# A change to a kernel

A Trainium2 kernel in raw Bass. Each change is traced through the code before it is run; then its result is given, and at the end why.

## The kernel

This version passes the check below. Parts that the changes do not touch are left out, as marked.

~~~python
import math
from contextlib import ExitStack
import concourse.bass as bass
from concourse import mybir
F32 = mybir.dt.float32
F32R = mybir.dt.float32r
BF16 = mybir.dt.bfloat16
ALU = mybir.AluOpType
ACT = mybir.ActivationFunctionType
AX = mybir.AxisListType
NB = 4
TOK = 256
CH = 2048
NI = 128
SC = 1.0 / float(128.0 ** 0.5)
# ... lines 16 to 26 left out
    def wait_ge(self, sem, value):
        if value > self.made.get(sem.name, 0):
            self.engine.wait_ge(sem, value)
            self.made[sem.name] = value
def f32(ap):
    return ap.bitcast(F32)
COLS = {}
def _cols():
    at = 0
# ... lines 36 to 56 left out
QSCALE = {18: 0.25, 21: 1.0 / 16.0, 24: 8.0 ** -0.5}
# ... lines 58 to 77 left out
def mm3(pe, o, wh, wl, xh, xl, first, last, skip=False):
    pe.matmul(o, wh, xh, start=first, stop=False, skip_group_check=skip)
    pe.matmul(o, wh, xl, start=False, stop=False, skip_group_check=skip)
    return pe.matmul(o, wl, xh, start=False, stop=last, skip_group_check=skip)
def ln_stats(dve, w, S, tag, k, src, scr, rms=False):
    st, mv, rs = scr["st"], scr["mv"], scr["rs"]
# ... lines 84 to 93 left out
def ln_rsqrt(pool, w, S, tag, k, scr, eps, neghalf, rms=False):
# ... lines 95 to 103 left out
def ln_norm(dve, w, S, tag, k, src, scr, rms=False):
# ... lines 105 to 114 left out
    return {"st": sb("bnst" + n, [128, 2, 6]), "mv": sb("bnmv" + n, [128, 2, 2]),
            "rs": sb("bnrs" + n, [128, 6]), "xn": sb("xn" + n, [128, 2, 256])}
# ... lines 117 to 156 left out
class Common:
    def __init__(self, nc, top, dram):
        self.nc, self.dram = nc, dram
        self.S = Sems(nc, top)
# ... lines 161 to 164 left out
        self.W, self.slot = {}, {}
# ... lines 166 to 179 left out
    def col(self, name, i, j=0, n=1):
        at = COLS[name, i][0] + j
        return self.cols[:, at:at + n]
def piece_sp(c, k):
    S, r, p = c.S, k % 4, PIECES[k]
# ... lines 185 to 190 left out
def piece_parts(c, k):
# ... lines 192 to 197 left out
    scale = (SC if chunk < 16 else QSCALE.get(chunk, 1.0)) if j == 0 else 1.0
    w = c.W[slot]
    return src, w[:, 512 * j:512 * j + 512], w[:, CH + 512 * j:CH + 512 * j + 512], scale
def piece_act(c, k):
    S, w = c.S, c.act_w
    src, hi, lo, scale = piece_parts(c, k)
# ... lines 204 to 214 left out
        c.act.activation(hi, src, ACT.Identity, scale=scale).then_inc(S["act_split"])
    else:
        c.act.copy(hi, src).then_inc(S["act_split"])
def piece_dve(c, k):
    S, w = c.S, c.dve_w
    src, hi, lo, scale = piece_parts(c, k)
# ... lines 221 to 235 left out
        self.sb = sb = c.tiles()
        self.hTh, self.hTl = sb("mhTh", [128, 2, 512], F32R), sb("mhTl", [128, 2, 512], F32R)
        self.G = sb("G", [128, 2, 512])
# ... lines 239 to 253 left out
    S, w = c.S, c.pe_w
# ... lines 255 to 264 left out
def mlp_ahead_dve(c, s, b, x):
    S, dve, w, m, scr = c.S, c.dve, c.dve_w, s.m, s.scr(c, b)
# ... lines 267 to 272 left out
    elif x == "scale":
        w.wait_ge(S["m_hT"], 4 * m + b + 1)
        for d in range(2):
            ps = s.M[b][:, d * 256:d * 256 + 256]
# ... lines 277 to 287 left out
    sp, w, S = c.sp, c.sp_w, c.S
# ... lines 289 to 298 left out
def mlp_pe(c, s, prev, nxt):
    S, pe, w, m = c.S, c.pe, c.pe_w, s.m
    ca, cb = 16 + {0: 0, 1: 3, 2: 6}[m], 16 + {0: 1, 1: 4, 2: 7}[m]
    def fc1(i):
        g, f = i // 8, i % 8
        W = c.W[s.wa]
# ... lines 305 to 319 left out
    def fc2(i):
        g, f = i // 8, i % 8
        W = c.W[s.wb]
# ... lines 323 to 360 left out
    S, act, w, m = c.S, c.act, c.act_w, s.m
# ... lines 362 to 381 left out
    S, dve, w, m = c.S, c.dve, c.dve_w, s.m
# ... lines 383 to 414 left out
    S, pool, w, m = c.S, c.pool, c.pool_w, s.m
# ... lines 416 to 443 left out
    S = c.S
# ... lines 445 to 466 left out
        self.OTh, self.OTl = sb("OTh", [128, 256], F32R), sb("OTl", [128, 256], F32R)
        self.nm, self.ls, self.rl = (sb(n, [128, 4, 2]) for n in ("nm", "ls", "rl"))
# ... lines 469 to 477 left out
    S, sp, w, dram = c.S, c.sp, c.sp_w, c.dram
# ... lines 479 to 495 left out
def attn_pe(c, s, nxt):
    S, pe, w = c.S, c.pe, c.pe_w
# ... lines 498 to 507 left out
    def queries_keys(i):
        a, b, h = dec(i)
        ch, p, o = 8 * a + h // 2, h // 2, (h % 2) * 128
        n, W = 4 * a + b, c.W[h // 2]
# ... lines 512 to 516 left out
        for d in range(2):
            at = d * 256 + o
            mm3(pe, s.QKB[:, 0:256], W[:, at:at + 128], W[:, CH + at:CH + at + 128],
                c.hTh[:, d, x], c.hTl[:, d, x], d == 0, d == 1)
        for d in range(2):
            at = 512 + d * 256 + o
# ... lines 523 to 525 left out
    def values(i):
        a, b, h = dec(i)
        p, t = h // 2, i % 2
        W = c.W[p]
        w.wait_ge(S["dve_split"], chunk_done(8 * a + p, 2))
        if t == 0:
            w.wait_ge(S["dve_v"], i // 2)
        for d in range(2):
            t0, at = b * 256 + t * 128, 1024 + d * 256
            m = mm3(pe, s.VB[:, t * 256:t * 256 + 256], c.CTh[:, d, t0:t0 + 128], c.CTl[:, d, t0:t0 + 128],
                    W[:, at:at + 256], W[:, CH + at:CH + at + 256], d == 0, d == 1)
        if t == 1:
            m.then_inc(S["pe_v"])
    def scores(i):
        j = i % 2
        w.wait_ge(S["dve_kl"], i + 1)
        w.wait_ge(S["pool_kcol"], i + 1)
        w.wait_ge(S["act_exp"], i)
        for t, bank in enumerate((s.S0, s.S1)):
            m = mm3(pe, bank[:, 0:258], s.QTh[:, j, t * 128:t * 128 + 128], s.QTl[:, j, t * 128:t * 128 + 128],
                    s.KT[:, j, 0, :], s.KT[:, j, 1, :], True, True)
        m.then_inc(S["pe_s"])
# ... lines 548 to 555 left out
    def attend(i):
        a, b, h = dec(i)
        j, o = (i // 2) % 2, (h % 2) * 128
        w.wait_ge(S["dve_pt"], i + 1)
        w.wait_ge(S["dve_v"], i // 2 + 1)
        w.wait_ge(S["dve_ot"], i)
        for k in range(2):
            m = mm3(pe, s.OTB[:, 0:256], s.Vh[:, j, k, o:o + 128], s.Vl[:, j, k, o:o + 128],
                    s.PTh[:, k, :], s.PTl[:, k, :], k == 0, k == 1)
        m.then_inc(S["pe_o"])
    def project(i):
        a, b, h = dec(i)
        n, p = i // 16, h // 2
        W, o = c.W[p], 1536 + (h % 2) * 256
        w.wait_ge(S["dve_ot"], i + 1)
        w.wait_ge(S["dve_split"], chunk_done(8 * a + p, 3))
        if h == 0:
            w.wait_ge(S["dve_x"], n)
        for t in range(2):
            m = mm3(pe, s.accB[:, t * 256:t * 256 + 256], s.OTh[:, t * 128:t * 128 + 128],
                    s.OTl[:, t * 128:t * 128 + 128], W[:, o:o + 256], W[:, CH + o:CH + o + 256],
                    h == 0 and t == 0, False, skip=True)
        m.then_inc(S["pe_w"])
# ... lines 579 to 594 left out
    def value_biases(a):
# ... lines 596 to 599 left out
        for h in range(16):
            W, o = c.W[h // 2], 1536 + (h % 2) * 256
# ... lines 602 to 637 left out
def attn_act(c, s, nxt):
    S, act, w = c.S, c.act, c.act_w
# ... lines 640 to 652 left out
    def exps(i):
        r = i % 4
        w.wait_ge(S["pe_pT"], i - 2)
        w.wait_ge(S["dve_rl"], i - 3)
        for t, bank in enumerate((s.S0, s.S1)):
            w.wait_ge(S["dve_max"], 2 * i + t + 1)
            m = act.activation(s.E[:, i % 3, t, 0:257], bank[:, 0:257], ACT.Exp, bias=s.nm[:, r, t:t + 1],
                               accum_out=s.ls[:, r, t:t + 1])
        m.then_inc(S["act_exp"])
    def values(i):
        w.wait_ge(S["pe_v"], i // 2 + 1)
        w.wait_ge(S["pe_o"], i - 3)
        act.copy(s.Vh[:, (i // 2) % 2], s.VB[:]).then_inc(S["act_v"])
# ... lines 666 to 713 left out
def attn_dve(c, s, nxt):
    S, dve, w = c.S, c.dve, c.dve_w
# ... lines 716 to 718 left out
    def stats(n):
# ... lines 720 to 724 left out
    def norm(n):
# ... lines 726 to 739 left out
    def maxima(i):
        r = i % 4
        w.wait_ge(S["pe_s"], i + 1)
        w.wait_ge(S["act_exp"], i - 3)
        for t, bank in enumerate((s.S0, s.S1)):
            dve.tensor_reduce(s.nm[:, r, t:t + 1], bank[:, 0:257], AX.X, ALU.max, negate=True
                              ).then_inc(S["dve_max"])
# ... lines 747 to 755 left out
    def values(i):
        j = (i // 2) % 2
        w.wait_ge(S["act_v"], i // 2 + 1)
        dve.tensor_tensor(s.Vl[:, j], s.VB[:].rearrange("p (a b) -> p a b", a=2), f32(s.Vh[:, j]),
                          ALU.subtract).then_inc(S["dve_v"])
# ... lines 761 to 852 left out
    S, pool, w = c.S, c.pool, c.pool_w
# ... lines 854 to 898 left out
def attn_end(c, w):
    S = c.S
# ... lines 901 to 903 left out
    w.wait_ge(S["dve_split"], 92)
    w.wait_ge(S["dve_x"], 8)
# ... lines 906 to 927 stand in the diff
        self.nh, self.d, self.nkv = nh, d, nkv = {1: (16, 16, 16), 2: (16, 16, 16), 3: (32, 8, 8)}[l]
# ... lines 929 to 938 stand in the diff
        self.ch = 16 + {1: 2, 2: 5, 3: 8}[l]
# ... lines 940 to 948 stand in the diff
    def take_batch(self, j):
        self.main = self.main if self.Q else self.c_tiles()
        sb = self.main
        if j < self.NR:
            self.Q[j] = sb("Q", [128, self.P, 256], F32R)
            self.K[j] = sb("K", [128, self.KP, self.NK], F32R)
        self.V[j] = sb("V", [128, self.nkt, self.nkv, 32])
    def take_first(self, c):
# ... lines 957 to 964 stand in the diff
        else:
            self.mask = c.dram[f"mask{self.l}"]
            self.mraw = sb("mraw", [128, 2, 256], self.mask.dtype)
# ... lines 968 to 978 stand in the diff
        self.rows = sb("rows", [128, 2, 128], F32R)
        if self.l == 3:
            self.Em = sb("Em", [128, 4, 256], BF16)
        if self.l == 3:
            self.identR = sb("identR", [128, 128], F32R)
        sb = self.rest
        self.OS = sb("OS", [128, 2, self.nh // 4, 256])
        self.On = sb("On", [128, 2, 256])
        self.rl = sb("rl", [128, 2, self.nh])
        self.OTh, self.OTl = sb("OTh", [128, 2, 256], F32R), sb("OTl", [128, 2, 256], F32R)
        if self.l == 3:
            self.gam, self.bet = sb("gam", [128, 256]), sb("bet", [128, 256])
            self.Yo = sb("Yo", [128, 2, 2, 256])
    def all(self, n):
# ... lines 993 to 1020 stand in the diff
    S = c.S
    w.wait_ge(S["dma_hq"], 64 * 4 * l)
# ... lines 1023 to 1027 left out
def heads_ones(c, s, j):
    pool = c.pool
    if j < s.NR:
        if s.l != 3:
            pool.memset(f32(s.Q[j][:]), 1.0)
        pool.memset(f32(s.K[j][:]), 1.0)
# ... lines 1034 to 1067 stand in the diff
    def slot_free():
        w.wait_ge(S["ones"], ONES[l] + min(b, s.NR - 1) + 1)
        if b >= s.NR:
            w.wait_ge(S["t_st"], s.o["st"] + (b - s.NR + 1) * s.nh * s.units)
    def spread(P, rows, dst, n, sem):
        for y in range(2):
            at = slice(64 * y + n, 64 * y + n + 3 * d - 2, 3)
            src = P[64 * y:64 * y + 64] if rows == 128 else P[0:64, 0, :]
            sp.dma_start(f32(dst[at]), f32(src)).then_inc(S[sem], 16)
    if x == "mask" and l == 3:
        if b >= 2:
            w.wait_ge(S["t_mx"], s.mx((b - 1) * s.nh))
            w.wait_ge(S["mask_low"], b - 1)
        sp.dma_start(s.M3[:, j], dram["mask3"][b].rearrange("(t p) s -> p t s", p=128)).then_inc(S[f"ld_m3{j}"], 16)
        sp.dma_start(s.MT[:, j], dram["mask3t"][b].rearrange("(s p) t -> p s t", p=128)).then_inc(S[f"ld_mt{j}"], 16)
    elif x == "mask":
        if b >= 2:
            w.wait_ge(S["mask_row"], s.pk(b) - 1)
# ... lines 1086 to 1092 left out
    elif x == "mask_out":
        w.wait_ge(S["mask_row"], s.pk(b) + 1)
        slot_free()
        for y in range(2):
            at = 64 * y + 3 * d
            sp.dma_start(f32(s.K[r][at:at + 1]), f32(s.mrow[0:s.KP, j, :])).then_inc(S[f"dma_mask{j}"], 16)
    elif x == "q_out":
        slot_free()
        w.wait_ge(S["hq"], s.pk(b) + 1)
        spread(s.qh, 128, s.Q[r], 0, "dma_hq")
        spread(s.qh, 128, s.Q[r], 1, "dma_hq")
        w.wait_ge(S["lq"], s.pk(b) + 1)
        spread(s.ql, 128, s.Q[r], 2, "dma_lq")
    elif x == "k_out":
        slot_free()
        rows, K = 64 if l == 3 else 128, s.K[r][:, :, 0:256]
        w.wait_ge(S["hk"], s.pk(b) + 1)
        spread(s.kh, rows, K, 0, "dma_hk")
# ... lines 1111 to 1117 stand in the diff
        spread(s.xh, 128, K, 0, "dma_hx")
        spread(s.xh, 128, K, 2, "dma_hx")
        w.wait_ge(S["lx"], b + 1)
        spread(s.xl, 128, K, 1, "dma_lx")
def heads_prep_pe(c, s, b, x):
    S, pe, w, l, W, ps = c.S, c.pe, c.pe_w, s.l, s.W, s.PB
    hTh, hTl, ctx = c.hTh[:, :, 0:256], c.hTl[:, :, 0:256], slice(b * 256, b * 256 + 256)
# ... lines 1125 to 1172 stand in the diff
    def high(name, idx, bias, P, rows, n):
        w.wait_ge(S["p" + name], idx + 1)
        w.wait_ge(S["dve_split"], STAGED[l])
        w.wait_ge(S["dma_h" + name], 64 * idx)
        for m in range(n):
            z = act.activation(P[0:rows, m, :], s.PB[0:rows, m * 256:m * 256 + 256], ACT.Identity, bias=bias(m))
        z.then_inc(S["h" + name])
    def tokens_free():
        if b == 0:
            w.wait_ge(S["m_f1"], 16 * (l - 1) + 8)
        else:
            w.wait_ge(S["pq"], s.pk(b))
# ... lines 1185 to 1205 stand in the diff
    j, Xb, hTh, hTl = b % 2, c.X[:, 2 * b:2 * b + 2, :], c.hTh[:, :, 0:256], c.hTl[:, :, 0:256]
    def low(name, idx, bias, H, L, rows, n):
# ... lines 1208 to 1213 left out
    def values(half):
        r, wd = b % s.NV, s.nkv * d
        w.wait_ge(S["ld_vb"], 16 * l)
        w.wait_ge(S["ones"], ONES[l] + min(b, s.NV - 1) + 1)
        if b >= s.NV:
            w.wait_ge(S["t_pv"], s.o["pv"] + (b - s.NV + 1) * (nh // 4))
        for t in range(2):
            z = dve.tensor_tensor(s.V[r][:, 2 * half + t, :, 0:d],
                                  s.PB[:, t * 256:t * 256 + wd].rearrange("p (h d) -> p h d", d=d),
                                  s.vb[:, 0:wd].rearrange("p (h d) -> p h d", d=d), ALU.add)
        z.then_inc(S[f"v{half}"])
    if x == "maskparts":
        w.wait_ge(S[f"ld_mt{j}"], 16 * (b // 2 + 1))
        if b >= 2:
            w.wait_ge(S["t_st"], s.o["st"] + (b - 1) * nh)
        raw = s.MT[:, j].rearrange("p a b -> p (a b)")
        dve.tensor_scalar(s.MTh[:, j, :], raw, BIG, None, ALU.max).then_inc(S["mask_high"])
        w.wait_ge(S["mask_high"], b + 1)
        dve.scalar_tensor_tensor(out=s.MTl[:, j, :], in0=raw, scalar=BIG, in1=f32(s.MTh[:, j, :]), op0=ALU.max,
                                 op1=ALU.subtract).then_inc(S["mask_low"])
# ... lines 1234 to 1236 left out
    elif x == "norm":
        ln_norm(dve, w, S, "ln", 12 + b, Xb, c.scr)
    elif x == "scale":
        w.wait_ge(S["h_T"], b + 1)
        for e in range(2):
# ... lines 1242 to 1264 stand in the diff
    S, pool, w, l, j = c.S, c.pool, c.pool_w, s.l, b % 2
    if x == "maskrow":
# ... lines 1267 to 1271 left out
            w.wait_ge(S[f"dma_mask{j}"], 32 * (2 * (l - 1) + b // 2))
        pool.tensor_scalar(s.mrow[:, j, 0:256], s.mraw[:, j, :], 0.0, BIG, ALU.is_equal, ALU.mult
# ... lines 1274 to 1280 stand in the diff
            w.wait_ge(S["h_T"], s.pk(b) + 1)
        w.wait_ge(S["ld_ob"], 16 * l)
        for t in range(2):
            z = pool.tensor_tensor(s.Y[:, 2 * b + t, :], c.X[:, 2 * b + t, :], s.ob[:], ALU.add)
        z.then_inc(S["h_xb"])
def heads_post_pe(c, s, b, x):
    S, pe, w, l, W = c.S, c.pe, c.pe_w, s.l, s.W
    nh, j = s.nh, b % 2
    if x[:2] == "po":
        q = int(x[2:])
        t, u = q // (nh // 16), q % (nh // 16)
        w.wait_ge(S["t_os"], s.o["os"] + (b + 1) * (nh // 4))
        if q == 0:
            w.wait_ge(S["h_y"], s.pk(b))
            w.wait_ge(S["m_x"], 4 * l)
        w.wait_ge(S["h_on"], s.po(b, q))
        for g in range(4):
            z = pe.transpose(s.MB[:, g * 128:g * 128 + 128], s.OS[:, j, 4 * u + g, t * 128:t * 128 + 128], c.ident[:])
        z.then_inc(S["h_po"])
# ... lines 1300 to 1315 stand in the diff
        w.wait_ge(S["h_onT"], s.pk(b) + 1)
        w.wait_ge(S["h_c"], s.pk(b))
        c.act.copy(s.OTh[:], s.MB[:]).then_inc(S["h_oth"])
def heads_post_dve(c, s, b, x):
    S, dve, w, d, nh = c.S, c.dve, c.dve_w, s.d, s.nh
    if x[:2] == "on" and x != "onT":
# ... lines 1322 to 1324 left out
        rl = s.rl[:, t, 16 * u:16 * u + 16]
        w.wait_ge(S["h_po"], s.po(b, q) + 1)
        w.wait_ge(S["h_onT"], s.pk(b))
        dve.reciprocal(rl, v[:, :, d]).then_inc(S["h_rl"])
        w.wait_ge(S["h_rl"], s.po(b, q) + 1)
        dve.tensor_tensor(s.On[:, t, 16 * d * u:16 * d * u + 16 * d].rearrange("p (h d) -> p h d", d=d),
                          v[:, :, 0:d], rl.unsqueeze(2).broadcast_to([128, 16, d]), ALU.mult).then_inc(S["h_on"])
    elif x == "otl":
        w.wait_ge(S["h_oth"], s.pk(b) + 1)
# ... lines 1334 to 1348 left out
    S, pool, w = c.S, c.pool, c.pool_w
# ... lines 1350 to 1362 left out
def heads_sp(c, s):
    S, sp, w, dram, l = c.S, c.sp, c.sp_w, c.dram, s.l
    mlp_end(c, w, l - 1)
# ... lines 1366 to 1376 stand in the diff
                         ).then_inc(S[f"st_out{b % 2}"], 16)
    if l == 3:
        w.wait_ge(S["st_out0"], 32)
        w.wait_ge(S["st_out1"], 32)
def heads_pe(c, s, nxt):
    S, pe, w, l = c.S, c.pe, c.pe_w, s.l
    nh, nkt = s.nh, s.nkt
    def ready(b):
        for x in "qk":
            w.wait_ge(S["dma_h" + x], 64 * (s.pk(b) + 1))
            w.wait_ge(S["dma_l" + x], 32 * (s.pk(b) + 1))
        if l == 2:
            w.wait_ge(S["dma_hx"], 64 * (b + 1))
# ... lines 1390 to 1436 stand in the diff
        if l == 2:
            w.wait_ge(S["v1"], b + 1)
        w.wait_ge(S["t_ex"], s.o["ex"] + (i0 + 4) * s.units)
# ... lines 1440 to 1486 stand in the diff
        if b >= 2:
            w.wait_ge(S["h_po"], s.po(b - 1, 0))
        act.copy(s.OS[:, j, g, :], s.OB[:, 0:256]).then_inc(S["t_os"])
    def maxima_rows(g):
# ... lines 1491 to 1493 left out
        act.copy(s.rows[0:4 * s.G, g % 2, :], s.RB[0:4 * s.G, 0:128]).then_inc(S["t_rows"])
    mlp_end(c, w, l - 1)
# ... lines 1496 to 1537 stand in the diff
                dve.tensor_tensor_reduce(out=s.Em[:, (2 * i + e) % 4], in0=s.SB[y][:, e * 256:e * 256 + 256],
# ... lines 1539 to 1561 stand in the diff
        n, nm, np = s.o["g"] + g + 1, s.nm[:, g % 4].rearrange("p (q y) t -> p y q t", y=2), s.np[:, g % 2]
        w.wait_ge(S["t_mx"], s.mx((g + 1) * s.G))
        w.wait_ge(S["t_rT"], n - 2)
        pool.tensor_copy(np[:, :, 0], nm).then_inc(S["t_nh"])
        w.wait_ge(S["t_nh"], n)
        pool.tensor_tensor(np[:, :, 1], nm, f32(np[:, :, 0]), ALU.subtract).then_inc(S["t_np"])
    def maxima_rows(g):
        b, pair, n = g * s.G // s.nh, g * s.G % s.nh // 2, s.G // 2
        w.wait_ge(S["t_rows"], s.o["g"] + g + 1)
        for y in range(2):
            at = 64 * y + s.R
            pool.dma_start(f32(s.Q[b % s.NR][at:at + 2, pair:pair + n, :]),
# ... lines 1574 to 1593 stand in the diff
    dram = {"x": x_in, "ctx": ctx_in, "mask1": mask1, "mask2": mask2, "mask3": mask3, "mask3t": mask3t, "wts": wts,
            "cols": cols_in, "rows": rows_in, "ident": ident_in, "out": out}
    with ExitStack() as top:
        c = Common(nc, top, dram)
        S, sb = c.S, c.tiles()
        c.X = sb("X", [128, NB * 2, 256])
# ... lines 1600 to 1603 left out
        c.units = sb("units", [128, 256], BF16)
        c.hTh, c.hTl = sb("hTh", [128, 2, 512], F32R), sb("hTl", [128, 2, 512], F32R)
        c.scr = ln_scratch(sb, "")
        c.CTh, c.CTl = sb("CTh", [128, 2, NB * TOK], F32R), sb("CTl", [128, 2, NB * TOK], F32R)
# ... lines 1608 to 1659 left out
def layouts(i):
    import numpy as np
    A = {n: np.asarray(v) for n, v in i.items()}
# ... lines 1663 to 1665 left out
    for a in (1, 2):
        wq, wk, wv, wo = (A[f"L0_xattn_{n}{a}"] for n in ("wq", "wk", "wv", "wo"))
        for p in range(8):
            parts = [dt(w[:, 256 * p:256 * p + 256]).reshape(128, 512) for w in (wq, wk, wv)]
# ... lines 1670 to 1690 left out
    last = [dt(w).reshape(128, -1) for w in (
# ... lines 1692 to 1718 left out
    ctx = np.ascontiguousarray(A["ctx_2048"].reshape(1024, 256).T)
# ... lines 1720 to 1740 left out
~~~

## The check

Each version is built for the chip and then run in the instruction-level simulator with its race detector on. The run must end, and the outputs must be finite and agree with the reference within bounds. A version can fail by a data race, a semaphore race, a deadlock, NaN or inf, wrong values, a read of memory that it has not written, or a refusal by the build. The simulator fills memory that was never written with NaN and refuses most reads of bytes that still belong to an earlier tile. The race detector takes semaphore waits and drains, with what follows from them, as order. Queue order serves between TensorE's matmuls and transposes, except in the row-tile case below; on another engine it does not order a compute instruction's write after an earlier compute instruction's read, whatever the distance. It also counts as data races, when nothing orders them, two engines on one PSUM bank and 32-partition quadrant, reads included; two matmuls from different row tiles of one tiling mode into one bank and quadrant; and two Pool instructions in which different Q7 cores both read or both write the same 16 partitions, the cores being counted from each operand's start partition. A wait on an engine's compute instruction covers its earlier compute instructions. Most reads of SBUF or PSUM bytes last written under another tensor's name are refused, padding included.

## Change 1, to the kernel above

~~~diff
--- before.py
+++ after.py
@@ -906,22 +906,35 @@
     w.wait_ge(S["pool_p"], NI)
 RING = {1: (3, 3), 2: (2, 2), 3: (2, 2)}
 GROUP = {1: 4, 2: 2, 3: 4}
-DELAY = {1: 6, 2: 4, 3: 5}
+TURN = {1: 2, 2: 3, 3: 2}
+LAG = {1: 13, 2: 17, 3: 13}
+KEPT = {1: 8, 2: 6, 3: 8}
 TILE_COUNTS = {"s": (64, 128, 128), "mx": (64, 128, 256), "st": (64, 128, 128), "ex": (64, 128, 128),
                "pv": (16, 16, 32), "os": (16, 16, 32), "g": (16, 32, 32)}
-IN_MLP = {1: {0: ["mask"], 4: ["maskrow"], 6: ["k"], 7: ["v0", "k_out", "mask_out"], 8: ["stats"], 9: ["norm"],
-              10: ["turn", "scale"], 11: ["parts"], 12: ["q"], 13: ["q_out"]},
-          2: {0: ["mask"], 4: ["maskrow"], 6: ["k"], 7: ["v0", "k_out", "mask_out"], 9: ["turn", "parts"], 10: ["q"],
-              11: ["q_out", "k1"], 12: ["k1_out", "v1"]},
-          3: {3: ["mask"], 6: ["k"], 7: ["v0", "k_out"], 8: ["maskparts"], 9: ["turn", "parts"], 10: ["q"],
-              11: ["q_out"]}}
-IN_LAYER = {1: {0: ["mask", "k", "stats"], 1: ["v0", "k_out", "norm", "maskrow"], 2: ["turn", "scale"],
-                3: ["parts", "mask_out"], 4: ["q"], 5: ["q_out"]},
-            2: {0: ["mask", "turn", "parts"], 1: ["q", "maskrow"], 2: ["k"], 3: ["k1"],
-                4: ["q_out", "k_out", "k1_out", "mask_out"], 5: ["v0"], 6: ["v1"]},
-            3: {0: ["mask", "turn", "parts"], 1: ["q"], 2: ["k"], 6: ["q_out", "k_out", "v0"], 8: ["maskparts"]}}
-NEXT_NORMS = {0: [(0, "stats")], 1: [(0, "norm")], 2: [(0, "turn"), (0, "scale")], 3: [(0, "parts")],
-              4: [(1, "stats")], 5: [(1, "norm")], 6: [(1, "turn"), (1, "scale")], 7: [(1, "parts")]}
+IN_MLP = {1: {0: ["mask"], 4: ["maskrow"], 6: ["k0", "k1", "kh", "kl"], 7: ["v0", "v1", "va", "k_out", "mask_out"],
+              8: ["stats"], 9: ["norm"], 10: ["turn", "scale"], 11: ["th", "tl"], 12: ["q0", "q1", "qh", "ql"],
+              13: ["q_out"]},
+          2: {0: ["mask"], 4: ["maskrow"], 6: ["k0", "k1", "kh", "kl"], 7: ["v0", "v1", "va", "k_out", "mask_out"],
+              9: ["turn", "th", "tl"], 10: ["q0", "q1", "qh", "ql"], 11: ["q_out", "x0", "x1", "xh", "xl"],
+              12: ["x_out", "v2", "v3", "vb"]},
+          3: {3: ["mask"], 6: ["k0", "kh", "kl"], 7: ["v0", "v1", "va", "k_out"], 8: ["maskparts"],
+              9: ["turn", "th", "tl"], 10: ["q0", "q1", "qh", "ql"], 11: ["q_out"]}}
+IN_LAYER = {1: {0: ["mask", "k0", "stats"], 1: ["k1", "kh"], 2: ["kl", "norm"], 3: ["k_out", "maskrow"],
+                4: ["turn", "scale", "mask_out"], 5: ["v0", "th"], 6: ["v1", "va", "tl"], 8: ["q0"], 9: ["q1", "qh"],
+                10: ["ql"], 11: ["q_out"]},
+            2: {0: ["mask", "turn", "th"], 1: ["tl", "maskrow"], 3: ["q0"], 4: ["q1", "qh"], 5: ["ql"], 7: ["k0"],
+                8: ["k1", "kh"], 9: ["kl"], 11: ["x0"], 12: ["x1", "xh"], 13: ["xl"],
+                15: ["v0", "mask_out", "q_out", "k_out", "x_out"], 16: ["v1", "va"], 19: ["v2"], 20: ["v3", "vb"]},
+            3: {0: ["mask", "turn", "th"], 1: ["tl"], 3: ["q0"], 4: ["q1", "qh"], 5: ["ql"], 7: ["k0", "kh"],
+                8: ["kl"], 11: ["v0"], 12: ["v1", "va", "q_out", "k_out"], 16: ["maskparts"]}}
+HELD = {1: ("kvtq", "ktvq"), 2: ("kvtqxw", "tqkxvw"), 3: ("kvtq", "tqkv")}
+POSTS = {1: [["po0", "on0"], ["po1", "on1"], ["onT", "oth"], ["otl"], ["c0"], ["c1", "y"]],
+         2: [["po0", "on0"], [], ["po1", "on1"], [], ["onT", "oth"], ["otl"], [], ["c0"], ["c1", "y"]],
+         3: [["po0", "on0"], ["po1", "on1"], ["po2", "on2"], ["po3", "on3"], ["onT", "oth"], ["otl"], ["c0"],
+             ["c1", "y"], ["fstats"], ["fnorm"]]}
+POSTS_MLP = [["po0", "on0"], ["po1", "on1"], ["onT", "oth", "otl"], ["c0", "c1", "y"]]
+NEXT_NORMS = {0: [(0, "stats")], 1: [(0, "norm")], 3: [(0, "turn"), (0, "scale")], 5: [(0, "parts")],
+              7: [(1, "stats")], 8: [(1, "norm")], 10: [(1, "turn"), (1, "scale")], 12: [(1, "parts")]}
 class Heads:
     def __init__(self, c, l, sl, n_x, Y):
         self.l, self.W, self.n_x, self.Y = l, c.W[sl], n_x, Y
@@ -929,10 +942,12 @@
         self.nkt = nkt = 4 if l == 2 else 2
         self.NK = 128 * nkt
         self.units = nkt // 2
-        self.G, self.D = GROUP[l], DELAY[l]
+        self.G, self.L = GROUP[l], LAG[l]
         self.NR, self.NV = RING[l]
         self.P, self.KP = nh // 2, nkv if l == 3 else nkv // 2
         self.N = NB * self.P
+        self.TB = 2 * self.P * self.units
+        self.T = NB * self.TB
         self.R = 3 * d + (0 if l == 3 else 1)
         self.rep, self.rp = nh // nkv, 2 if l == 3 else 1
         self.nm_t = 2 if l != 3 else 1
@@ -940,9 +955,6 @@
         self.o = {n: sum(k[:l - 1]) for n, k in TILE_COUNTS.items()}
         self.SB, self.STB, self.OB, self.MB, self.RB, self.PB = c.B[1:3], c.B[3:5], c.B[0], c.B[5], c.B[6], c.B[7]
         self.n_po = 2 * (nh // 16)
-        self.posts = [[f"po{q}", f"on{q}"] for q in range(self.n_po)] + [["onT", "oth", "otl"], ["c", "y"]]
-        if l == 3:
-            self.posts += [["fstats"], ["fnorm"]]
         self.qh, self.ql, self.kh, self.kl = (c.stage[:, n, :].bitcast(F32R).rearrange("p (a b) -> p a b", a=2)
                                               for n in range(4))
         self.Q, self.K, self.V = {}, {}, {}
@@ -957,8 +969,6 @@
         self.c_tiles = c.tiles
         self.rest = sb = c.tiles()
         self.take_batch(0)
-        self.vb, self.ob = sb("vb", [128, 256]), sb("ob", [128, 256])
-        self.qbs = sb("qbs", [128, 2])
         if self.l == 3:
             self.M3, self.MT = sb("M3", [128, 2, 2, 256]), sb("MT", [128, 2, 2, 256])
             self.MTh, self.MTl = sb("MTh", [128, 2, 512], F32R), sb("MTl", [128, 2, 512], F32R)
@@ -968,11 +978,13 @@
             self.mrow = sb("mrow", [128, 2, self.NK], F32R)
         if self.l == 2:
             self.xh, self.xl = sb("xh", [128, 2, 256], F32R), sb("xl", [128, 2, 256], F32R)
+        self.vb, self.ob = sb("vb", [128, 256]), sb("ob", [128, 256])
+        self.qbs = sb("qbs", [128, 2])
     def take_rest(self, c):
         for j in range(1, max(self.NR, self.NV)):
             self.take_batch(j)
         sb = self.main
-        self.NPT = 6
+        self.NPT = KEPT[self.l]
         self.PT = [sb("PT", [128, self.nkt, 256]) for _ in range(self.NPT)]
         self.nm = sb("nm", [128, 4, self.G, 2])
         self.np = sb("np", [128, 2, 2, 2, self.G // 2, 2], F32R)
@@ -993,28 +1005,31 @@
         return TILE_COUNTS[n][self.l - 1]
     def during(self, i):
         return IN_MLP[self.l].get(i, ())
-    def preps(self, p):
-        b = p // self.P + 1
-        return (b, IN_LAYER[self.l].get(p % self.P, ())) if 0 < b < NB else (0, ())
-    def norms(self, p):
-        return NEXT_NORMS.get(p - 3 * self.P, ()) if self.l < 3 else ()
-    def posts_at(self, p):
-        b, k = (p - self.D - 1) // self.P - 1, (p - self.D - 1) % self.P
-        return (b, self.posts[k]) if 0 <= b < (NB if self.l == 3 else 3) and k < len(self.posts) else (0, ())
+    def preps(self, n):
+        b = n // self.TB + 1
+        return (b, IN_LAYER[self.l].get(n % self.TB, ())) if 0 < b < NB else (0, ())
+    def norms(self, n):
+        return NEXT_NORMS.get(n - 3 * self.TB, ()) if self.l < 3 else ()
+    def posts_at(self, n):
+        b, k = divmod(n - self.L - 3 - (self.nkt + 1) // 2, self.TB)
+        return (b - 1, POSTS[self.l][k]) if 0 < b < (NB + 1 if self.l == 3 else 4) and k < len(POSTS[self.l]) else (0, ())
     def post_at(self, i):
-        return self.posts[i] if i < len(self.posts) else ()
+        return POSTS_MLP[i] if i < len(POSTS_MLP) else ()
     def steps(self):
-        return self.N + self.D + 2 + (len(self.posts) if self.l == 3 else 0)
+        return self.T + self.L + 3 + self.nkt + (len(POSTS[3]) if self.l == 3 else 0)
+    def unit(self, n):
+        return n // 2 // self.units, n // 2 % self.units, n % 2
     def pk(self, b):
         return 4 * (self.l - 1) + b
     def po(self, b, q):
         return {1: 0, 2: 8, 3: 16}[self.l] + b * self.n_po + q
-    def turns_at(self, p):
-        last = 2 * p - self.G
-        return [last // self.G] if last >= 0 and last % self.G == 0 and p <= self.N else []
-    def attends_at(self, p):
-        v = p - self.D - 1
-        return [v // 2] if 0 <= v < self.N and v % 2 == 1 else []
+    def turns_at(self, n):
+        g, r = divmod(n - TURN[self.l] + 1, self.G * self.units)
+        return [g - 1] if r == 0 and 0 < g <= 2 * self.N // self.G else []
+    def attends_at(self, n):
+        g, k = divmod(n - self.L - 1, 4 * self.units)
+        half = self.nkt // 2
+        return [(g - 1, half * k + e) for e in range(half)] if 0 < g <= self.N // 2 and k < 2 else []
     def mx(self, i):
         return self.o["mx"] + i * (1 if self.l == 1 else 2)
 def spread_done(c, w, l):
@@ -1034,34 +1049,26 @@
     pool.memset(s.V[j][:], 1.0).then_inc(c.S["ones"])
 def prep_bank_free(s, w, S, b, x):
     l, k = s.l, s.pk(b)
-    if b == 0 or l == 1:
-        if x == "k" and b == 0:
-            w.wait_ge(S["m_hf"], 4 * (l - 1) + 4)
-        elif x == "k":
-            w.wait_ge(S["lq"], k)
-        elif x == "v0":
-            w.wait_ge(S["lk"], k + 1)
-        elif x == "turn":
-            w.wait_ge(S["v0"], k + 1)
-        elif x == "k1":
-            w.wait_ge(S["lq"], k + 1)
-        elif x == "v1":
-            w.wait_ge(S["lx"], 1)
+    order = HELD[l][min(b, 1)]
+    if x != order[0]:
+        before = order[order.index(x) - 1]
+    elif b:
+        before, k, b = HELD[l][min(b - 1, 1)][-1], k - 1, b - 1
     else:
-        if x == "turn" and l == 2:
-            w.wait_ge(S["v1"], b)
-        elif x == "turn" and b == 1:
-            w.wait_ge(S["lq"], k)
-        elif x == "turn":
-            w.wait_ge(S["v0"], k)
-        elif x == "k":
-            w.wait_ge(S["lq"], k + 1)
-        elif x == "k1" or x == "v0" and l == 3:
-            w.wait_ge(S["lk"], k + 1)
-        elif x == "v0":
-            w.wait_ge(S["lx"], b + 1)
-        elif x == "v1":
-            w.wait_ge(S["v0"], k + 1)
+        w.wait_ge(S["m_hf"], 4 * (l - 1) + 4)
+        return
+    if before == "t" and l == 1:
+        w.wait_ge(S["h_hf"], b + 1)
+    elif before == "t":
+        w.wait_ge(S["h_lo"], k + 1)
+    elif before == "v":
+        w.wait_ge(S["v0"], k + 1)
+    elif before == "w":
+        w.wait_ge(S["v1"], b + 1)
+    elif before == "x":
+        w.wait_ge(S["lx"], b + 1)
+    else:
+        w.wait_ge(S["l" + before], k + 1)
 def heads_prep_sp(c, s, b, x):
     S, sp, w, dram, l = c.S, c.sp, c.sp_w, c.dram, s.l
     j, r, d = b % 2, b % s.NR, s.d
@@ -1111,7 +1118,7 @@
         spread(s.kh, rows, K, 2, "dma_hk")
         w.wait_ge(S["lk"], s.pk(b) + 1)
         spread(s.kl, rows, K, 1, "dma_lk")
-    elif x == "k1_out":
+    elif x == "x_out":
         slot_free()
         K = s.K[r][:, :, 256:512]
         w.wait_ge(S["hx"], b + 1)
@@ -1125,48 +1132,61 @@
     def weights():
         for j in range(3 if l == 3 else 4):
             w.wait_ge(S["dve_split"], chunk_done(s.ch, j))
-    def project(at, rh, rl, n):
-        for m in range(n):
-            for e in range(2):
-                o = at(m, e)
-                z = mm3(pe, ps[:, m * 256:m * 256 + 256], W[:, o:o + 128], W[:, CH + o:CH + o + 128],
-                        rh[:, e, :], rl[:, e, :], e == 0, e == 1)
+    def project(at, rh, rl, m):
+        for e in range(2):
+            o = at(m, e)
+            z = mm3(pe, ps[:, m * 256:m * 256 + 256], W[:, o:o + 128], W[:, CH + o:CH + o + 128],
+                    rh[:, e, :], rl[:, e, :], e == 0, e == 1)
         return z
     def k_at(m, e):
         return 512 + e * 256 + m * 128 if l != 3 else 1024 + e * 64
-    def values(lh, ll, t0):
+    def values(lh, ll, t0, t):
         wd = s.nkv * s.d
-        for t in range(2):
-            for e in range(2):
-                o = 1024 + e * 256 if l != 3 else 1152 + e * 64
-                k = slice(t0 + t * 128, t0 + t * 128 + 128)
-                z = mm3(pe, ps[:, t * 256:t * 256 + wd], lh[:, e, k], ll[:, e, k], W[:, o:o + wd],
-                        W[:, CH + o:CH + o + wd], e == 0, e == 1)
+        for e in range(2):
+            o = 1024 + e * 256 if l != 3 else 1152 + e * 64
+            k = slice(t0 + t * 128, t0 + t * 128 + 128)
+            z = mm3(pe, ps[:, t * 256:t * 256 + wd], lh[:, e, k], ll[:, e, k], W[:, o:o + wd],
+                    W[:, CH + o:CH + o + wd], e == 0, e == 1)
         return z
-    if x in ("turn", "q", "k", "v0", "k1", "v1"):
-        prep_bank_free(s, w, S, b, x)
     if x == "turn":
+        prep_bank_free(s, w, S, b, "t")
         if l == 1:
             w.wait_ge(S["ln_xn"], 13 + b)
             turn4(pe, ps, c.scr["xn"], c.ident).then_inc(S["h_T"])
         else:
             w.wait_ge(S[s.n_x[0]], s.n_x[1] + b)
             turn4(pe, ps, c.X[:, 2 * b:2 * b + 2, :], c.ident).then_inc(S["h_T"])
-    elif x == "q":
+    elif x in ("q0", "q1"):
         weights()
+        prep_bank_free(s, w, S, b, "q")
         w.wait_ge(S["h_lo"], s.pk(b) + 1)
-        project(lambda m, e: e * 256 + m * 128, hTh, hTl, 2).then_inc(S["pq"])
-    elif x == "k":
+        z = project(lambda m, e: e * 256 + m * 128, hTh, hTl, int(x[1]))
+        if x == "q1":
+            z.then_inc(S["pq"])
+    elif x in ("k0", "k1"):
         weights()
-        project(k_at, c.CTh[:, :, ctx], c.CTl[:, :, ctx], s.nm_t).then_inc(S["pk"])
-    elif x == "v0":
-        values(c.CTh, c.CTl, b * 256).then_inc(S["pe_v0"])
-    elif x == "k1":
+        prep_bank_free(s, w, S, b, "k")
+        z = project(k_at, c.CTh[:, :, ctx], c.CTl[:, :, ctx], int(x[1]))
+        if x == "k1" or l == 3:
+            z.then_inc(S["pk"])
+    elif x in ("v0", "v1"):
+        weights()
+        prep_bank_free(s, w, S, b, "v")
+        z = values(c.CTh, c.CTl, b * 256, int(x[1]))
+        if x == "v1":
+            z.then_inc(S["pe_v0"])
+    elif x in ("x0", "x1"):
+        prep_bank_free(s, w, S, b, "x")
         w.wait_ge(S["h_lo"], s.pk(b) + 1)
-        project(k_at, hTh, hTl, 2).then_inc(S["px"])
-    elif x == "v1":
+        z = project(k_at, hTh, hTl, int(x[1]))
+        if x == "x1":
+            z.then_inc(S["px"])
+    elif x in ("v2", "v3"):
+        prep_bank_free(s, w, S, b, "w")
         w.wait_ge(S["h_lo"], s.pk(b) + 1)
-        values(hTh, hTl, 0).then_inc(S["pe_v1"])
+        z = values(hTh, hTl, 0, int(x[1]) - 2)
+        if x == "v3":
+            z.then_inc(S["pe_v1"])
 def heads_prep_act(c, s, b, x):
     S, act, w, l = c.S, c.act, c.act_w, s.l
     hTh = c.hTh[:, :, 0:256]
@@ -1185,21 +1205,21 @@
             if l == 2:
                 w.wait_ge(S["px"], b)
                 w.wait_ge(S["pe_v1"], b)
-    if x == "parts" and l == 1:
+    if x == "th" and l == 1:
         w.wait_ge(S["h_hf"], b + 1)
         tokens_free()
         act.copy(hTh, c.scr["xn"][:]).then_inc(S["h_hi"])
-    elif x == "parts":
+    elif x == "th":
         w.wait_ge(S["h_T"], s.pk(b) + 1)
         tokens_free()
         act.copy(hTh, s.PB[:].rearrange("p (a b) -> p a b", a=2)).then_inc(S["h_hi"])
-    elif x == "q":
+    elif x == "qh":
         w.wait_ge(S["qbs"], l)
         high("q", s.pk(b), lambda m: s.qbs[:, m:m + 1], s.qh, 128, 2)
-    elif x == "k":
+    elif x == "kh":
         rows = 64 if l == 3 else 128
         high("k", s.pk(b), lambda m: c.col("kb", l, m)[0:rows], s.kh, rows, s.nm_t)
-    elif x == "k1":
+    elif x == "xh":
         high("x", b, lambda m: c.col("kb", l, m), s.xh, 128, 2)
 def heads_prep_dve(c, s, b, x):
     S, dve, w, l, d, nh = c.S, c.dve, c.dve_w, s.l, s.d, s.nh
@@ -1242,23 +1262,23 @@
             z = dve.tensor_scalar(c.scr["xn"][:, e, :], s.PB[:, e * 256:e * 256 + 256], c.col("l_s", 1, e),
                                   c.col("l_o", 1, e), ALU.mult, ALU.add)
         z.then_inc(S["h_hf"])
-    elif x == "parts":
+    elif x == "tl":
         w.wait_ge(S["h_hi"], s.pk(b) + 1)
         src = c.scr["xn"][:] if l == 1 else s.PB[:].rearrange("p (a b) -> p a b", a=2)
         dve.tensor_tensor(hTl, src, f32(hTh), ALU.subtract).then_inc(S["h_lo"])
-    elif x == "q":
+    elif x == "ql":
         low("q", s.pk(b), lambda m: s.qbs[:, m:m + 1], s.qh, s.ql, 128, 2)
-    elif x == "k":
+    elif x == "kl":
         rows = 64 if l == 3 else 128
         if b == 0:
             dve.tensor_scalar(s.qbs[:], c.col("qb", l, 0, 2), QSCALE[s.ch], None, ALU.mult).then_inc(S["qbs"])
         low("k", s.pk(b), lambda m: c.col("kb", l, m)[0:rows], s.kh, s.kl, rows, s.nm_t)
-    elif x == "k1":
+    elif x == "xl":
         low("x", b, lambda m: c.col("kb", l, m), s.xh, s.xl, 128, 2)
-    elif x == "v0":
+    elif x == "va":
         w.wait_ge(S["pe_v0"], s.pk(b) + 1)
         values(0)
-    elif x == "v1":
+    elif x == "vb":
         w.wait_ge(S["pe_v1"], b + 1)
         values(1)
 def heads_prep_pool(c, s, b, x):
@@ -1274,7 +1294,7 @@
                            ).then_inc(S["mask_row"])
     elif x == "stats":
         ln_rsqrt(pool, w, S, "ln", 12 + b, c.scr, 1e-5, c.neghalf)
-    elif x == "parts":
+    elif x == "th":
         if l == 1:
             w.wait_ge(S["ln_xn"], 13 + b)
         else:
@@ -1300,16 +1320,16 @@
     elif x == "onT":
         w.wait_ge(S["h_on"], s.po(b + 1, 0))
         turn4(pe, s.MB, s.On, c.ident).then_inc(S["h_onT"])
-    elif x == "c":
+    elif x in ("c0", "c1"):
+        t = int(x[1])
         w.wait_ge(S["h_otl"], s.pk(b) + 1)
         oo = 1536 if l != 3 else 512
-        for t in range(2):
-            for e in range(2):
-                o = oo + e * 256
-                z = mm3(pe, s.MB[:, t * 256:t * 256 + 256], s.OTh[:, e, t * 128:t * 128 + 128],
-                        s.OTl[:, e, t * 128:t * 128 + 128], W[:, o:o + 256], W[:, CH + o:CH + o + 256],
-                        e == 0, e == 1)
-        z.then_inc(S["h_c"])
+        for e in range(2):
+            o = oo + e * 256
+            z = mm3(pe, s.MB[:, t * 256:t * 256 + 256], s.OTh[:, e, t * 128:t * 128 + 128],
+                    s.OTl[:, e, t * 128:t * 128 + 128], W[:, o:o + 256], W[:, CH + o:CH + o + 256], e == 0, e == 1)
+        if t == 1:
+            z.then_inc(S["h_c"])
 def heads_post_act(c, s, b, x):
     S, w = c.S, c.act_w
     if x == "oth":
@@ -1366,11 +1386,11 @@
     if l == 3:
         sp.dma_start(s.gam[:], dram["rows"][ROWS["gamma"]]).then_inc(S["ld_gam"], 16)
         sp.dma_start(s.bet[:], dram["rows"][ROWS["beta"]]).then_inc(S["ld_bet"], 16)
-    for p in range(s.steps()):
-        b, steps = s.preps(p)
+    for n in range(s.steps()):
+        b, steps = s.preps(n)
         for x in steps:
             heads_prep_sp(c, s, b, x)
-        b, steps = s.posts_at(p - 1)
+        b, steps = s.posts_at(n - 1)
         if "fnorm" in steps:
             w.wait_ge(S["f_out"], b + 1)
             sp.dma_start(dram["out"][b].rearrange("(t p) d -> p t d", p=128), s.Yo[:, b % 2]
@@ -1390,47 +1410,56 @@
             w.wait_ge(S["dma_lx"], 32 * (b + 1))
         if l != 3:
             w.wait_ge(S[f"dma_mask{b % 2}"], 32 * (2 * (l - 1) + b // 2 + 1))
-    def scores(p, t):
-        b, q, r = p // s.P, p % s.P, p // s.P % s.NR
-        if q == 0:
-            ready(b)
-        if p == 0:
-            w.wait_ge(S["m_gelu"], 16 * l)
-        for y in range(2):
-            at = slice(64 * y, 64 * y + s.R)
-            if l == 2:
-                w.wait_ge(S["t_mx"], s.o["mx"] + 4 * p + 2 * t + y - 1)
-                pe.matmul(s.SB[y][:], s.Q[r][at, q, t * 128:t * 128 + 128], s.K[r][at, q, :], start=True, stop=True
-                          ).then_inc(S["t_s"])
-            else:
-                w.wait_ge(S["t_mx"], s.mx(2 * p + y - 1))
-                for e in range(2):
-                    z = pe.matmul(s.SB[y][:, e * 256:e * 256 + 256], s.Q[r][at, q, e * 128:e * 128 + 128],
-                                  s.K[r][at, q // s.rp, :], start=True, stop=True)
-                z.then_inc(S["t_s"])
-    def weights_by_key(p, u):
-        b, q, r = p // s.P, p % s.P, p // s.P % s.NR
-        g, n = 2 * p // s.G, (p * s.units + u) * 2
-        w.wait_ge(S[f"dma_rows{g % 2}"], 32 * ((s.o["g"] + g) // 2 + 1))
-        if p == 0:
-            w.wait_ge(S["m_x"], 4 * (l - 1) + 2)
-        if l == 3:
-            w.wait_ge(S["mask_low"], b + 1)
-            w.wait_ge(S["ident_r"], 1)
-            w.wait_ge(S["t_ex"], s.o["ex"] + n)
-        for k, y in ((0, 0), (0, 1), (1, 0), (1, 1)) if l == 3 else ((0, 0), (1, 0), (0, 1), (1, 1)):
-            at, o = slice(64 * y, 64 * y + s.R + 2), (2 * u + k) * 128
-            w.wait_ge(S["t_ex"], s.o["ex"] + n + y - 1)
-            z = pe.matmul(s.STB[y][:, k * 256:k * 256 + 256], s.K[r][at, q // s.rp, o:o + 128], s.Q[r][at, q, :],
-                          start=l != 3 or k == 0, stop=l != 3, skip_group_check=l == 3)
-            if l != 3 and k == 1:
-                z.then_inc(S["t_st"])
-        if l == 3:
-            for y in range(2):
-                pe.matmul(s.STB[y][:], s.identR[:], s.MTh[:, b % 2, :], start=False, stop=False, skip_group_check=True)
-                pe.matmul(s.STB[y][:], s.identR[:], s.MTl[:, b % 2, :], start=False, stop=True, skip_group_check=True
-                          ).then_inc(S["t_st"])
-    def attend(gi):
+    def by_query(n, e):
+        p, u, y = s.unit(n)
+        q, r = p % s.P, p // s.P % s.NR
+        at = slice(64 * y, 64 * y + s.R)
+        if l != 2:
+            z = pe.matmul(s.SB[y][:, 256 * e:256 * e + 256], s.Q[r][at, q, 128 * e:128 * e + 128],
+                          s.K[r][at, q // s.rp, :], start=True, stop=True)
+        elif e == 0:
+            z = pe.matmul(s.SB[y][:], s.Q[r][at, q, u * 128:u * 128 + 128], s.K[r][at, q, :], start=True, stop=True)
+        if e == (0 if l == 2 else 1):
+            z.then_inc(S["t_s"])
+    def by_key(n, e):
+        p, u, y = s.unit(n)
+        q, r = p % s.P, p // s.P % s.NR
+        at, o = slice(64 * y, 64 * y + s.R + 2), (2 * u + e) * 128
+        z = pe.matmul(s.STB[y][:, 256 * e:256 * e + 256], s.K[r][at, q // s.rp, o:o + 128], s.Q[r][at, q, :],
+                      start=l != 3 or e == 0, stop=l != 3, skip_group_check=l == 3)
+        if l != 3 and e == 1:
+            z.then_inc(S["t_st"])
+    def add_mask(n):
+        b, bank = n // s.TB, s.STB[n % 2]
+        pe.matmul(bank[:], s.identR[:], s.MTh[:, b % 2, :], start=False, stop=False, skip_group_check=True)
+        pe.matmul(bank[:], s.identR[:], s.MTl[:, b % 2, :], start=False, stop=True, skip_group_check=True
+                  ).then_inc(S["t_st"])
+    def scores(n):
+        m = n - s.L
+        if n < s.T:
+            if n % s.TB == 0:
+                ready(n // s.TB)
+            if n < 2:
+                w.wait_ge(S["m_gelu"], 16 * l)
+            w.wait_ge(S["t_mx"], s.o["mx"] + (n - 1) * (2 if l == 3 else 1))
+        if 0 <= m < s.T:
+            p, u, y = s.unit(m)
+            g = 2 * p // s.G
+            w.wait_ge(S[f"dma_rows{g % 2}"], 32 * ((s.o["g"] + g) // 2 + 1))
+            w.wait_ge(S["t_ex"], s.o["ex"] + m - 1)
+            if m < 2:
+                w.wait_ge(S["m_x"], 4 * (l - 1) + 2)
+            if l == 3:
+                w.wait_ge(S["mask_low"], p // s.P + 1)
+                w.wait_ge(S["ident_r"], 1)
+        for e in range(2):
+            if n < s.T:
+                by_query(n, e)
+            if 0 <= m < s.T:
+                by_key(m, e)
+        if l == 3 and 0 <= m < s.T:
+            add_mask(m)
+    def attend(gi, k):
         b, g = gi // (nh // 4), gi % (nh // 4)
         i0 = 4 * gi
         w.wait_ge(S["v0"], s.pk(b) + 1)
@@ -1440,47 +1469,42 @@
         w.wait_ge(S["t_os"], s.o["os"] + gi)
         if gi == 0:
             w.wait_ge(S["m_x"], 4 * (l - 1) + 3)
-        for k in range(nkt):
-            for q in range(4):
-                z = pe.matmul(s.OB[32 * q:32 * q + 32, 0:256], s.V[b % s.NV][:, k, (4 * g + q) // s.rep, :],
-                              s.PT[(i0 + q) % s.NPT][:, k, :], start=k == 0, stop=k == nkt - 1, skip_group_check=True)
-        z.then_inc(S["t_pv"])
+        for q in range(4):
+            z = pe.matmul(s.OB[32 * q:32 * q + 32, 0:256], s.V[b % s.NV][:, k, (4 * g + q) // s.rep, :],
+                          s.PT[(i0 + q) % s.NPT][:, k, :], start=k == 0, stop=k == nkt - 1, skip_group_check=True)
+        if k == nkt - 1:
+            z.then_inc(S["t_pv"])
     def turn_maxima(g):
         w.wait_ge(S["t_np"], s.o["g"] + g + 1)
         w.wait_ge(S["t_rows"], s.o["g"] + g)
         pe.transpose(s.RB[0:4 * s.G, 0:128], f32(s.np[:, g % 2]).rearrange("p y a q t -> p (y a q t)"), c.ident[:]
                      ).then_inc(S["t_rT"])
-    for p in range(s.steps()):
-        for u in range(s.units):
-            if p < s.N:
-                scores(p, u)
-            if 0 <= p - s.D < s.N:
-                weights_by_key(p - s.D, u)
-        for g in s.turns_at(p):
+    for n in range(s.steps()):
+        scores(n)
+        for g in s.turns_at(n):
             turn_maxima(g)
-        for gi in s.attends_at(p):
-            attend(gi)
-        b, steps = s.preps(p)
+        for gi, k in s.attends_at(n):
+            attend(gi, k)
+        b, steps = s.posts_at(n)
+        for x in steps:
+            heads_post_pe(c, s, b, x)
+        b, steps = s.preps(n)
         for x in steps:
             heads_prep_pe(c, s, b, x)
-        b, steps = s.posts_at(p)
-        for x in steps:
-            heads_post_pe(c, s, b, x)
-        for b, x in s.norms(p):
+        for b, x in s.norms(n):
             if x == "turn":
                 if b == 0:
                     w.wait_ge(S["lq"] if l == 1 else S["v1"], 4)
                 mlp_turn(c, nxt, b)
 def heads_act(c, s, nxt):
     S, act, w, l = c.S, c.act, c.act_w, s.l
-    def exps(p):
-        for u in range(s.units):
-            for y in range(2):
-                n, i = (p * s.units + u) * 2 + y, 2 * p + y
-                w.wait_ge(S["t_st"], s.o["st"] + n + 1)
-                w.wait_ge(S["t_pv"], s.o["pv"] + (i - s.NPT) // 4 + 1)
-                act.activation(s.PT[i % s.NPT][:, 2 * u:2 * u + 2, :].rearrange("p a b -> p (a b)"), s.STB[y][:],
-                               ACT.Exp).then_inc(S["t_ex"])
+    def exps(n):
+        p, u, y = s.unit(n)
+        i = 2 * p + y
+        w.wait_ge(S["t_st"], s.o["st"] + n + 1)
+        w.wait_ge(S["t_pv"], s.o["pv"] + (i - s.NPT) // 4 + 1)
+        act.activation(s.PT[i % s.NPT][:, 2 * u:2 * u + 2, :].rearrange("p a b -> p (a b)"), s.STB[y][:], ACT.Exp
+                       ).then_inc(S["t_ex"])
     def attended(gi):
         b, g, j = gi // (s.nh // 4), gi % (s.nh // 4), gi // (s.nh // 4) % 2
         w.wait_ge(S["t_pv"], s.o["pv"] + gi + 1)
@@ -1496,42 +1520,43 @@
     if l == 3:
         w.wait_ge(S["ld_ident"], 16)
         act.copy(s.identR[:], c.ident[:]).then_inc(S["ident_r"])
-    for p in range(s.steps()):
-        b, steps = s.preps(p - 1)
+    for n in range(s.steps()):
+        b, steps = s.preps(n - 1)
         for x in steps:
             heads_prep_act(c, s, b, x)
-        b, steps = s.posts_at(p - 1)
+        b, steps = s.posts_at(n - 1)
         for x in steps:
             heads_post_act(c, s, b, x)
-        for b, x in s.norms(p - 1):
+        for b, x in s.norms(n - 1):
             if x == "parts":
                 w.wait_ge(S["pq"], 4 * l)
                 if l == 2:
                     w.wait_ge(S["px"], 4)
                     w.wait_ge(S["pe_v1"], 4)
                 mlp_high(c, nxt, b)
-        if 0 <= p - s.D < s.N:
-            exps(p - s.D)
-        for g in s.turns_at(p):
+        if 0 <= n - s.L < s.T:
+            exps(n - s.L)
+        for g in s.turns_at(n):
             maxima_rows(g)
-        for gi in s.attends_at(p):
-            attended(gi)
+        for gi, k in s.attends_at(n):
+            if k == s.nkt - 1:
+                attended(gi)
 def heads_dve(c, s, nxt):
     S, dve, w, l = c.S, c.dve, c.dve_w, s.l
-    def maxima(i, t):
-        g, h, y = i // s.G, i % s.G, i % 2
+    def maxima(n):
+        p, u, y = s.unit(n)
+        i = 2 * p + y
+        g, h = i // s.G, i % s.G
         nm = s.nm[:, g % 4, h, :]
         w.wait_ge(S["t_np"], s.o["g"] + g - 3)
+        w.wait_ge(S["t_s"], s.o["s"] + n + 1)
         if l == 1:
-            w.wait_ge(S["t_s"], s.o["s"] + i + 1)
             dve.tensor_reduce(nm, s.SB[y][:].rearrange("p (a b) -> p a b", a=2), AX.X, ALU.max, negate=True
                               ).then_inc(S["t_mx"])
         elif l == 2:
-            w.wait_ge(S["t_s"], s.o["s"] + 4 * (i // 2) + 2 * t + y + 1)
-            dve.tensor_reduce(nm[:, t:t + 1], s.SB[y][:], AX.X, ALU.max, negate=True).then_inc(S["t_mx"])
+            dve.tensor_reduce(nm[:, u:u + 1], s.SB[y][:], AX.X, ALU.max, negate=True).then_inc(S["t_mx"])
         else:
             j = i // s.nh % 2
-            w.wait_ge(S["t_s"], s.o["s"] + i + 1)
             w.wait_ge(S[f"ld_m3{j}"], 16 * (i // s.nh // 2 + 1))
             for e in range(2):
                 w.wait_ge(S["t_mx"], s.o["mx"] + 2 * i + e - 3)
@@ -1539,23 +1564,17 @@
                                          in1=s.M3[:, j, e, :], scale=-1.0, scalar=3.4e38, op0=ALU.add,
                                          op1=ALU.min, accum_out=nm[:, e:e + 1]).then_inc(S["t_mx"])
     mlp_end(c, w, l - 1)
-    for p in range(s.steps()):
-        if p < s.N:
-            maxima(2 * p, 0)
-            if l == 2:
-                maxima(2 * p + 1, 0)
-        b, steps = s.preps(p - 1)
+    for n in range(s.steps()):
+        b, steps = s.preps(n - 1)
         for x in steps:
             heads_prep_dve(c, s, b, x)
-        b, steps = s.posts_at(p - 1)
+        b, steps = s.posts_at(n - 1)
         for x in steps:
             heads_post_dve(c, s, b, x)
-        for b, x in s.norms(p - 1):
+        for b, x in s.norms(n - 1):
             mlp_ahead_dve(c, nxt, b, x)
-        if p < s.N:
-            if l == 2:
-                maxima(2 * p, 1)
-            maxima(2 * p + 1, 1)
+        if n < s.T:
+            maxima(n)
 def heads_pool(c, s, nxt):
     S, pool, w, l = c.S, c.pool, c.pool_w, s.l
     def maxima_parts(g):
@@ -1574,20 +1593,20 @@
                            f32(s.rows[4 * n * y:4 * n * y + 4 * n, g % 2, :])).then_inc(S[f"dma_rows{g % 2}"], 16)
     mlp_end(c, w, l - 1)
     heads_ones(c, s, 1)
-    for p in range(s.steps()):
-        for g in s.turns_at(p - 1):
+    for n in range(s.steps()):
+        for g in s.turns_at(n - 1):
             maxima_rows(g)
-        for g in s.turns_at(p):
+        for g in s.turns_at(n):
             maxima_parts(g)
-        if p == 2 and max(s.NR, s.NV) > 2:
+        if n == 4 and max(s.NR, s.NV) > 2:
             heads_ones(c, s, 2)
-        b, steps = s.preps(p - 1)
+        b, steps = s.preps(n - 1)
         for x in steps:
             heads_prep_pool(c, s, b, x)
-        b, steps = s.posts_at(p - 1)
+        b, steps = s.posts_at(n - 1)
         for x in steps:
             heads_post_pool(c, s, b, x)
-        for b, x in s.norms(p - 1):
+        for b, x in s.norms(n - 1):
             if x == "stats":
                 mlp_rsqrt(c, nxt, b)
 def program(nc, x_in, ctx_in, mask1, mask2, mask3, mask3t, wts, cols_in, rows_in, ident_in, out):
~~~

### Trace

**Step 1. Hunks in order.**
- Constants: `DELAY` becomes `TURN`, `LAG` (13, 17, 13) and `KEPT` (8, 6, 8). The prep and post tables are rewritten per unit, not per pair.
- `Heads.__init__`: `TB` and `T` are added and `posts` is removed.
- `take_first`/`take_rest`: `vb`, `ob`, `qbs` are taken later, and the `PT` ring size comes from `KEPT`.
- Schedule helpers `preps`, `posts_at`, `turns_at`, `attends_at` now count units.
- `prep_bank_free` is rewritten from `HELD` and guards bank `PB`.
- Prep: the PE steps are split into halves (`k0`/`k1`, `v0`/`v1`), with the same semaphores on the second half (in layer 3 `pk` is on `k0`); the steps on ACT, DVE and Pool are renamed (`kh`, `va`, `th`) and stay whole. The post `c` is split likewise on `MB`.
- `heads_pe`: `scores(n)` interleaves `by_query` (banks `SB`) and `by_key` (banks `STB`); `attend(gi, k)` does one key tile in `OB`.
- `heads_act`, `heads_dve`, `heads_pool`: one unit per trip.

**Step 2. Counts per layer.** `TB = 2 * P * units` gives 16, 32, 32, and `T = NB * TB` gives 64, 128, 128. That equals `TILE_COUNTS` "s" and "st". Maxima add one `t_mx` per unit in layers 1 and 2 and two in layer 3, giving 64, 128, 256. The "mx" row agrees.

**Step 3. `PB` hand-over.** Does each holder wait for the last reader? Layer 1 begins "kvtq", then "ktvq". For `k`, b = 1, `before` is "q" with k - 1, so the wait is `lq` >= k. After "t", `h_hf` >= b + 1 covers `scale`, which read `PB`. After "v" the wait is `v0`, after "w" it is `v1`, and after "x" it is `lx`. In layer 2, "tqkxvw" matches the trip order 0, 3, 7, 11, 15, 19. Each `else` name ("lk", "lq") exists in the old code. Each half projection opens its own columns after the previous group in the bank is finished, so a later `start` erases no partial sum still in use. Closed by the waits in `prep_bank_free`.

**Step 4. Score banks.** `by_query(n)` writes `SB[n % 2]` and waits `t_mx` >= o + (n - 1), in layer 3 o + 2 * (n - 1), which means maxima 0 to n - 2 have finished. The last reader of that bank is maxima n - 2, so it is safe. `by_key(m)` waits `t_ex` >= o + m - 1, which covers exp m - 2, the last reader of `STB[m % 2]`. All lags are odd, so the two streams use opposite row halves but distinct banks.

**Step 5. `PT` ring.** In layer 1, exp for head 8 needs `t_pv` >= (8 - 8)//4 + 1 = 1. `attends_at` gives group 0 at n - 13 = 5 and 6, before unit 8. In layer 2, head 6 starts at unit 12 and needs group 0, which runs at units 9 and 10. Head 10 starts at unit 20 and needs group 1, at units 17 and 18. Group 0 reads need `t_ex` of 8, and units 0 to 7 are exponentiated by then. The ring is sound.

**Step 6. Turn of the maxima.** In layer 1, `turns_at` fires at n = 5, 9, ..., after maxima 0 to 3 on DVE trip 3. Pool starts the row DMA on trip 6; `by_key(0)` comes on trip 13. In layer 2 the turn fires at n = 6, 10, ... and unit 0 by key is on trip 17. No cycle appears here.

**Step 7. Value ring, layer 1.** DVE `values` has `if b >= s.NV: w.wait_ge(S["t_pv"], s.o["pv"] + (b - s.NV + 1) * (nh // 4))`. `RING[1]` gives NV = 3, so only b = 3 waits. `va` is table trip 6, so n = 38, met by DVE on trip 39. Batch 0's last group is gi = 3, g = 4, at n = 14 + 16 + 1 = 31. PE has passed that without needing maxima 39, so the wait clears.

**Step 8. Value ring, layer 2.** `RING[2]` gives NV = 2, so b = 2 waits for all four groups of batch 0. Where does `va` fall? `preps(48)` gives b = 48//32 + 1 = 2 and 48 % 32 = 16, which is `["v1", "va"]`. DVE runs `s.preps(n - 1)`, so `va` is on its trip 49, ahead of `maxima(49)` in that trip.

Where does the fourth `t_pv` come? gi = 3 needs g = 4 in `divmod(n - 18, 8)`, so n = 50 gives key tiles 0 and 1 and n = 51 gives 2 and 3. `t_pv` is incremented only `if k == nkt - 1`, that is k = 3, on PE trip 51.

What does PE trip 51 need first? `scores(51)` is called before `attend`, with n < T = 128, and waits `t_mx` >= o + 50. Each layer-2 maximum increments once, so this needs maxima 0 to 49. `maxima(49)` stands behind `va` on DVE.

So DVE holds at `va` until `t_pv` reaches o + 4; PE holds at `scores(51)` until `maxima(49)`, before issuing the matmul that would raise `t_pv`. Each waits for the other.

**Step 9. Can anything break the ring?** Does another line raise `t_pv`? In the printed code only `attend` does, and `maxima` is the only source of `t_mx`. Could the DVE instruction order be altered? This is raw Bass: the queue is in order, and a wait on DVE holds what follows. The base from earlier layers is exact: `o["pv"]` is 16 and `o["mx"]` is 64, so no surplus counts help. PE does reach trip 51: `scores(50)` needs 49 maxima, which exist by DVE trip 48, and trip 48 gives `pe_v0`, letting DVE arrive at the `t_pv` wait. In the old loop `maxima(2 * p, 0)` stood before the preps of the same trip, and the attends ran on a different lag.

**Step 10. Layer 3 as a second case.** NV = 2, nh = 32, so b = 2 needs eight groups. `va` is table trip 12, n = 44, so DVE trip 45. Group 7 is g = 8: n = 14 + 32 + k, its increment on trip 47. `scores(47)` waits `t_mx` >= o + 92, so maxima 0 to 45, and `maxima(45)` is behind `va`. The same ring closes here.

**Step 11. Remaining places.** The SP steps `q_out` and `k_out` in layer 2 are on trip 47 and wait `t_st` of unit 31, on PE trip 48; only SP waits there, and PE trip 48 does not depend on it. Posts of layer 1 start at n = 33, after the last attend at 31. The split accumulation in `OB` has only `attend` writing that bank, and `start` is set on k = 0 per quadrant. `PT` grows by two 2 KiB tiles in layers 1 and 3; the total cannot be formed from the printed lines. Loads into the moved `vb` and `ob` are in left-out lines.

**Step 12. Weighing.** The mutual wait in layer 2 depends on no timing: it follows from program order on DVE and PE with exact counts, and recurs in layer 3. No earlier failure was found in layer 1; the space total and the moved tiles are only possible faults. The forecast is a hang in layer 2, batch 2: DVE at `va`, PE at `scores(51)`.

Verdict before the run: it deadlocks (chance of passing: 4 in 100).

### Result

The version deadlocked.

~~~text
DeadlockException: Deadlock detected!
simulate(): machine quiescent with 15 timeline(s) still parked — deadlock:
  Core 0: DVE waits for PE, PE waits for DVE.
  Core 0: DVE is stuck at I-16893 (TensorTensor, kernel.py:1241): s_t_pv (Sem207) is 19 and must be >= 20. PE I-15381 (Matmult, kernel.py:1473) would add 1, but comes 11 instructions after I-15370, where PE is stuck; 44 
~~~

## Trying a fix

Step 8 found it: 20 is o["pv"] 16 plus four groups; 19 lacks I-15381, gi 3's last tile. I-16893 is `va` on DVE; I-15370 is PE, at `scores(51)` by the trace. The text after "44" is cut. Step 10's layer 3 ring needs the same cure.

~~~diff
--- before.py
+++ after.py
@@ -925,7 +925,8 @@
             2: {0: ["mask", "turn", "th"], 1: ["tl", "maskrow"], 3: ["q0"], 4: ["q1", "qh"], 5: ["ql"], 7: ["k0"],
                 8: ["k1", "kh"], 9: ["kl"], 11: ["x0"], 12: ["x1", "xh"], 13: ["xl"],
-                15: ["v0", "mask_out", "q_out", "k_out", "x_out"], 16: ["v1", "va"], 19: ["v2"], 20: ["v3", "vb"]},
+                15: ["v0", "mask_out", "q_out", "k_out", "x_out"], 16: ["v1"], 17: ["va"], 19: ["v2"],
+                20: ["v3", "vb"]},
             3: {0: ["mask", "turn", "th"], 1: ["tl"], 3: ["q0"], 4: ["q1", "qh"], 5: ["ql"], 7: ["k0", "kh"],
-                8: ["kl"], 11: ["v0"], 12: ["v1", "va", "q_out", "k_out"], 16: ["maskparts"]}}
+                8: ["kl"], 11: ["v0"], 12: ["v1", "q_out", "k_out"], 13: ["va"], 16: ["maskparts"]}}
 HELD = {1: ("kvtq", "ktvq"), 2: ("kvtqxw", "tqkxvw"), 3: ("kvtq", "tqkv")}
 POSTS = {1: [["po0", "on0"], ["po1", "on1"], ["onT", "oth"], ["otl"], ["c0"], ["c1", "y"]],
~~~

In layer 2 `va` moves to DVE trip 50, behind `maxima(49)`, so `scores(51)` and the fourth group can issue. In layer 3 it moves to trip 46, behind `maxima(45)`, which releases PE trip 47. Batch 3 repeats both. `v2` waits later on PE trip 51, after `attend`, so it closes no ring. Slack is nil but order is exact. Left-out lines and faults not yet reached in layer 3 are the remaining risk. Chance of passing: 80 in 100.

The patched version passed the check.

The run confirms that the hang is gone and that nothing behind it fails the check; it was not run on a chip. Both lines were tried together, so the layer 3 line is not proven alone. The patch cures the fault: no wait is dropped, and `va` only comes one trip later. It gives up one trip of room between `va` and `v2` in layer 2.

## Why change 1 failed

A wait in an in-order queue may only count events that the other engine can reach without work queued behind that wait. The rule follows from the code's own queues and counts. In the original kernel batch 2's `v0` came on DVE trip 14 and group 3's attend on PE trip 12, so the slot was already being released. The Trainium skill's hang page lists unsatisfiable semaphore waits, so a chip would hang too.

The trace in hindsight. The forecast of a deadlock was right, and steps 8 and 9 decided it. Step 10's second ring, in layer 3, recounts correctly but was not seen in a run, since layer 2 hangs first; the patched version does not have it. The open doubts of step 11, the space total and the loads into the moved `vb` and `ob` in left-out lines, are settled for the check: the patched version leaves those lines alone and passes.

To carry over. When a loop is re-timed so that prep work waits on a ring slot, compare the trip on which the slot is released with the trip of the waiting step, and check what the releasing engine must first receive from work queued behind that wait.
